# Transformer block: attention, then two groups of routed top-2 experts

A Trainium2 kernel in raw Bass, and a series of changes to it. Each change is traced through the code, then its result is given.

The first phase runs attention and routing, and lists each token's row, with a mark in column D naming its place in `dram["y"]`, in per-expert regions of `dram["rows"]`; the rows of the last batch are listed by `list_stage` in the second phase. The second phase runs NT = 159 tiles of 128 rows for each of NG = 2 groups, N = 318 in all. VectorE first works out, for each tile, its expert, its first row, and `again`, the count of leading rows that repeat an earlier tile or are blank, and go to `spare` rows. Then sp loads tiles into eight `x_rows` slots, PE, ACT and VectorE compute the expert, VectorE forms `spot` indices and copies results into six `y_rows` slots, and Pool scatters them with `place_y`. Counting semaphores order the engines; `s_placed` has one semaphore per `y_rows` slot.

## The inputs

The reference program's inputs, by name, type and shape:

~~~text
L0_attn_x: float32 [8, 1024, 256]
L0_attn_Wq: float32 [256, 256]
L0_attn_bq: float32 [256]
L0_attn_Wk: float32 [256, 256]
L0_attn_bk: float32 [256]
L0_attn_Wv: float32 [256, 256]
L0_attn_bv: float32 [256]
L0_attn_Wo: float32 [256, 256]
L0_attn_bo: float32 [256]
L0_ffn_router_w0: float32 [256, 32]
L0_ffn_wg0: float32 [32, 256, 128]
L0_ffn_wu0: float32 [32, 256, 128]
L0_ffn_wd0: float32 [32, 128, 256]
L0_ffn_router_w1: float32 [256, 32]
L0_ffn_wg1: float32 [32, 256, 128]
L0_ffn_wu1: float32 [32, 256, 128]
L0_ffn_wd1: float32 [32, 128, 256]
~~~

## The kernel

This version passes the check below. Parts that the changes do not touch are left out, as marked.

~~~python
import numpy as np
import concourse.bass as bass
from concourse import mybir
from contextlib import ExitStack
F32, BF16, I32, U32 = mybir.dt.float32, mybir.dt.bfloat16, mybir.dt.int32, mybir.dt.uint32
F32R = mybir.dt.float32r
ALU, ACT, AX = mybir.AluOpType, mybir.ActivationFunctionType, mybir.AxisListType
P = 128
L, D, H, DH = 1024, 256, 16, 16
DC = D // P
G = 4
HALF = 512
KC = L // P
UPB = H // G
STEPS = (L // HALF) * KC
SPB = UPB * STEPS
LEAD = STEPS + 10
NPART, NTERM = 2, 3
Q_RUNS, K_RUNS = ((0, 0, 1), (1, 0, 2)), ((0, 0, 2), (2, 0, 1))
ROWS = NTERM * DH
XROWS = ROWS + NPART
SIDE = P // 2
PAIRS_U = G // 2
STACK_DMAS = 2 * (len(Q_RUNS) + len(K_RUNS))
NSTK = 3
NBR, NAR, NPR = 3, 2, 3
VW = DH + 1
PV_LAG = 2
TOP12 = -4096
EPS = 1e-5
NE, HID, NG, TOPK = 32, 128, 2, 2
RSQRT_SEED = 0x5F3759DF
def n_tiles(tokens):
    return (tokens * TOPK + NE * (P - 1)) // P
def const_layout(tiles):
    at, out = 0, {}
    for name, width in (("ident", P), ("tri", P), ("iota", max(tiles, P)),
                        ("scan", NG * NE * KC), ("pid", 1), ("spots", TOPK)):
        out[name] = (at, width)
        at += width
    return out, at
# ... lines 42 to 60 left out
BLANK = 4
ROW = D + 1
NSET = 4
SPILL = 3 * P
LISTS = NG * TOPK
QUARTERS = 4
QUARTER = L // QUARTERS
HEADS = (0, 2, 1, 3)
MAX_STEPS, NORM_STEPS, TOP_STEPS, ROUTE_STEPS, RANK_STEPS = 2, 2 * KC + 13, 2 * KC * NG + 2, 8, 11
SPLIT_STEPS = 8
SPILL_STEPS = 5
def home(nb):
    return nb * L - 2 * P
def region(nb):
    return P + home(nb)
def list_rows(nb):
    return NE * region(nb) + 2 * SPILL
def scatter_rows(pool, source, g, kk, index, dram):
    return pool.indirect_dma_start(dram["rows"][g], bass.IndirectOffsetOnAxis(ap=index, axis=0), source, None)
def attention_phase(nc, nb, dram, keep, cols):
# ... lines 81 to 101 left out
    with ExitStack() as ctx:
        sb = lambda name, shape, dt=F32: ctx.enter_context(nc.sbuf_tensor(name + "_sb", shape, dt))
        ps = lambda name, shape: ctx.enter_context(nc.psum_tensor(name, shape, F32))
        sem = lambda name: ctx.enter_context(nc.semaphore(name))
# ... lines 106 to 188 left out
        def rotate(eng, b, c, which):
            at = pool_no[("split", (b, c))] + 3 * which
            n = b * DC + c
            f = feat[which]
            eng.wait_ge(s_bdrain, b_no[("QK"[which], b, c, QUARTERS - 1)] + 1)
            eng.wait_ge(s_swap, 16 * 2 * (2 * n + which + 1))
            eng.tensor_tensor(f[:, :], f[:, :], trig[:, 0, :], ALU.mult).then_inc(s_pool, 1)
            eng.tensor_tensor(swapped[:, :], swapped[:, :], trig[:, 1, :], ALU.mult).then_inc(s_pool, 1)
            eng.wait_ge(s_pool, at + 2)
            eng.tensor_tensor(f[:, :], f[:, :], swapped[:, :], ALU.add).then_inc(s_pool, 1)
        def lower(eng, b, c, which):
            n = b * DC + c
            eng.wait_ge(s_mask, 2 * n + which + 1)
            if n:
                eng.wait_ge(s_parts, 16 * 2 * n)
            eng.tensor_tensor(parts[which][:, 1, :], feat[which][:, :], parts[which][:, 0, :],
                              ALU.subtract).then_inc(s_pool, 1)
# ... lines 206 to 214 left out
        def norm_o(eng, b):
# ... lines 216 to 218 left out
            for c in range(DC):
                o = o_feat[b % 2][:, c, :]
                eng.tensor_tensor(o, o, o_den[:, c, :], ALU.mult).then_inc(s_pool, 1)
                eng.wait_ge(s_pool, at + 2 * c + 1)
                eng.tensor_scalar(o, o, bias[:, 2, c:c + 1], None, ALU.add).then_inc(s_pool, 1)
        def choose(pool, b):
            n = KC * NG
# ... lines 226 to 230 left out
            if b >= 2:
                pool.wait_ge(s_rank, RANK_STEPS * (b - 1))
            pool.tensor_scalar(keep["weight"][:, 0, :, tile], by(denom[:, :]), 0.5, None, ALU.mult).then_inc(s_route, 1)
            for kk in range(TOPK):
                pool.tensor_copy(keep["expert"][:, kk, :, half], by(top_idx[:, :, kk])).then_inc(s_route, 1)
# ... lines 236 to 238 left out
        def rank_sums(pool, b):
# ... lines 240 to 253 left out
            if b == nb - 1:
                pool.wait_ge(s_spill, SPILL_STEPS)
                pool.wait_ge(s_rank, at + 6)
                far = totals[:, :].rearrange("p (g t e) -> p g t e", g=NG, t=KC)
                pool.tensor_scalar(far, rr, float(region(nb)), None, ALU.is_ge).then_inc(s_rank, 1)
                pool.wait_ge(s_rank, at + 7)
                pool.tensor_tensor(far, far, keep["spill"][:, :, :].unsqueeze(2).to_broadcast([P, NG, KC, NE]),
# ... lines 261 to 269 left out
        def _(sp):
# ... lines 271 to 282 left out
            def parts_out(b, c, which):
                sp.wait_ge(s_pool, pool_no[("split", (b, c))] + 7 + which)
                sp.wait_ge(s_mask, 2 * (b * DC + c) + which + 1)
                sp.dma_start(dram["parts"][b * DC + c, which].rearrange("t p l -> p t l"),
                             parts[which][:, :, :]).then_inc(s_parts, 16)
            def stack(u):
# ... lines 289 to 291 left out
                if u >= NSTK:
                    sp.wait_ge(s_bfill, b_no[("S", STEPS * (u - NSTK + 1) - 1, HEADS[-1])] + 1)
                sp.wait_ge(s_ones, 2 * NSTK)
                for stk, which, runs in ((q_stack, 0, Q_RUNS), (k_stack, 1, K_RUNS)):
                    src = dram["parts"][b * DC + c, which].rearrange("t (r j) l -> (t r) j l", j=2 * G)
                    for side in range(2):
                        head = (g % 2) * G + side
                        for term, part, n in runs:
                            lo = side * SIDE + term * DH
                            sp.dma_start(stk[u % NSTK][lo:lo + n * DH, :, :],
                                         src[part * DH:(part + n) * DH, head:head + G - 1:2, :]
                                         ).then_inc(s_stack[u % NSTK], 16)
            def max_row(u):
                sp.wait_ge(s_bdrain, b_no[("M", u)] + 1)
# ... lines 306 to 323 left out
            def den_in(b):
                sp.wait_ge(s_oraw, 16 * (G + 1) * UPB * (b + 1))
                if b:
                    sp.wait_ge(s_recip, b)
                    sp.wait_ge(s_den, 16 * (2 + H) * b)
                sp.dma_start(den[:, :], dram["den"][b].rearrange("h (a l) -> (h a) l", a=P // H)).then_inc(s_den, 16)
# ... lines 330 to 332 left out
                if b:
                    sp.wait_ge(s_pool, norm_o_done(b - 1))
                sp.wait_ge(s_den, 16 * ((2 + H) * b + 2))
                for h in range(H):
                    lo = h % (P // DH) * DH
                    sp.dma_start(o_den[lo:lo + DH, h * DH // P, :],
                                 dram["inv"][b, h:h + 1, :].to_broadcast([DH, L])).then_inc(s_den, 16)
            def blank(i):
                g, at = divmod(i * BLANK, NE)
                rows = dram["rows"][g][0:NE * region(nb), :].rearrange("(e r) w -> r e w", e=NE)
                if i == 0:
                    sp.wait_ge(s_ones, 2 * NSTK + 4)
                if at == 0:
                    spill = dram["rows"][g][NE * region(nb):, :].rearrange("(e r) w -> r e w", e=2)
                    sp.dma_start(spill[0:P], keep["blank"][:, :].unsqueeze(1).to_broadcast([P, 2, ROW])).then_inc(s_blank, 16)
                sp.dma_start(rows[0:P, at:at + BLANK, :], keep["blank"][:, :].unsqueeze(1).to_broadcast([P, BLANK, ROW])
                             ).then_inc(s_blank, 16)
            def next_x(b):
                sp.wait_ge(s_bfill, max(b_no[("K", b - 1, 1, QUARTERS - 1)], b_no[("V", b - 1, KC - 1)]) + 1)
                sp.dma_start(x_t[:, :, :], dram["x_t"][b]).then_inc(s_xt, 16)
            def residual(b):
                if b:
                    sp.wait_ge(s_x1, 16 * b)
                    sp.wait_ge(s_bfill, b_no[("T", b - 1, KC // 2 - 1)] + 1)
                sp.dma_start(y[:, :, :], dram["x"][b]).then_inc(s_y, 16)
            def x1_out(b):
                sp.wait_ge(s_scaled, KC * (b + 1))
                sp.dma_start(dram["x1"][b * L:(b + 1) * L, :].rearrange("(t p) d -> p t d", p=P),
                             y[:, :, :]).then_inc(s_x1, 16)
            def stage_in(b, t):
                m = b * KC + t
                sp.wait_ge(s_x1, 16 * (b + 1))
                if m >= 2:
                    sp.wait_ge(s_list[t % 2], 16 * LISTS * (m // 2))
                sp.dma_start(stage[t % 2][:, :, 0:D], dram["x1"][m * P:(m + 1) * P, :].unsqueeze(1).to_broadcast([P, TOPK, D])
                             ).then_inc(s_stage[t % 2], 16)
# ... lines 369 to 398 left out
        def _(pool):
            for i in range(NSTK):
                for n, lo in enumerate((SIDE // 2, SIDE + SIDE // 2)):
                    pool.memset(k_stack[i][lo:lo + SIDE // 2, :, :], -1.0).then_inc(s_ones, 1)
            pool.wait_ge(s_ones, 2 * NSTK)
            pool.memset(v_sb[0][:, :], 1.0).then_inc(s_ones, 1)
            pool.wait_ge(s_ones, 2 * NSTK + 1)
            pool.memset(v_sb[1][:, :], 1.0).then_inc(s_ones, 1)
            pool.wait_ge(s_ones, 2 * NSTK + 2)
            pool.memset(ones_bf[:, :], 1.0).then_inc(s_ones, 1)
            pool.wait_ge(s_ones, 2 * NSTK + 3)
            pool.memset(keep["blank"][:, :], 0.0).then_inc(s_ones, 1)
            pool.wait_ge(s_ones, 2 * NSTK + 4)
            pool.wait_ge(s_par, 16 * 9)
            for _, name, args in pool_order:
# ... lines 414 to 431 left out
                elif name == "list":
# ... lines 433 to 438 left out
                    pool.wait_ge(s_stage[t % 2], 16 * (m // 2 + 1))
                    pool.tensor_copy(rows[:, :, D:ROW].bitcast(I32), keep["place"][:, :, m:m + 1]).then_inc(s_marked, 1)
                    pool.wait_ge(s_marked, m + 1)
                    for n, (g, kk) in enumerate((g, kk) for g in range(NG) for kk in range(TOPK)):
# ... lines 443 to 445 left out
        def _(act):
            filled = [0]
            def arrived():
                filled[0] += 1
                act.wait_ge(s_bfill, filled[0])
                return ps_b[(filled[0] - 1) % NBR]
# ... lines 452 to 459 left out
            def values(b, i):
                src = arrived()
                if b >= 2:
                    act.wait_ge(s_pv, SPB * (b - 1))
                act.activation(v_sb[b % 2][:, i * H * VW:(i + 1) * H * VW].rearrange("p (h d) -> p h d", d=VW)[:, :, 0:DH],
                               src[:, 0:D].rearrange("p (h d) -> p h d", d=DH), ACT.Copy).then_inc(s_bdrain, 1)
            def columns(b, i):
                src = arrived()
                act.wait_ge(s_parts, 16 * 2 * min((b + 2) * DC + 1, nb * DC))
                if i == 0 and b == nb - 1:
                    act.wait_ge(s_afill, a_no[("L", b - 1, KC // 2 - 1)] + 1)
                act.activation(x1_t[:, 2 * i:2 * i + 2, :, :], src[:, :].rearrange("p (a b c) -> p a b c", a=2, b=DC),
                               ACT.Copy).then_inc(s_bdrain, 1)
            def maxima_rows(u):
                src = arrived()
                if u:
                    act.wait_ge(s_mrow, 16 * 2 * NPART * u)
                act.activation(max_rows[:, :], src[0:G * KC * NPART, 0:P], ACT.Copy).then_inc(s_bdrain, 1)
            for t in range(first, steps_end):
                if 0 <= t < n_steps:
                    for j in HEADS:
# ... lines 481 to 483 left out
                        act.activation(probs[t % NPR][:, j, :], src[:, :], ACT.Exp,
                                       scale=float(DH) ** -0.5).then_inc(s_bdrain, 1)
                n = t - PV_LAG
                if 0 <= n < n_steps and n % KC == KC - 1:
# ... lines 488 to 512 left out
        def _(pe):
            b_next, a_next = [0], [0]
            def b_tile():
                n = b_next[0]
                b_next[0] += 1
                if n >= NBR:
                    pe.wait_ge(s_bdrain, n - NBR + 1)
                return ps_b[n % NBR]
            def a_tile():
                n = a_next[0]
                a_next[0] += 1
                if n >= NAR:
                    pe.wait_ge(s_adrain, n - NAR + 1)
                return ps_a[n % NAR]
# ... lines 527 to 536 left out
            def values(b, i):
                out = b_tile()
                for dc in range(DC):
                    ins = pe.matmul(out[:, 0:D], x_t[:, dc, i * P:(i + 1) * P], w_v[:, dc, :],
                                    start=dc == 0, stop=dc == DC - 1)
                ins.then_inc(s_bfill, 1)
# ... lines 543 to 550 left out
            def maxima_rows(u):
                out = b_tile()
                pe.wait_ge(s_max, MAX_STEPS * (u + 1))
                pe.transpose(out[0:G * KC * NPART, 0:P], max_parts[:, :, :, :].rearrange("p s i n -> p (s i n)"),
                             con("ident")).then_inc(s_bfill, 1)
            def project_out(b, i):
                out = a_tile()
# ... lines 558 to 588 left out
            def score(ta, side, kh, out):
                u, i = divmod(ta, STEPS)
                if i == 0 and kh == 0 and side == 1:
                    pe.wait_ge(s_stack[u % NSTK], 16 * STACK_DMAS * (u // NSTK + 1))
                jj, qt = divmod(i, KC)
                lo = side * SIDE
# ... lines 595 to 599 left out
            def pv(t):
# ... lines 601 to 613 left out
                ins.then_inc(s_pv, 1)
            pe.wait_ge(s_ones, 2 * NSTK + 3)
            pe.wait_ge(s_set, NSET)
            for t in range(first, steps_end):
                ta = t + LEAD
# ... lines 619 to 645 left out
        def _(vec):
            filled = [0]
            def arrived():
                filled[0] += 1
                vec.wait_ge(s_afill, filled[0])
                return ps_a[(filled[0] - 1) % NAR]
            def add_heads(b, i):
                src = arrived()
                vec.wait_ge(s_pool, pool_no[("bias_y", (b,))] + 1)
                vec.tensor_tensor(y[:, i, :], src[:, 0, 0:D], y[:, i, :], ALU.add).then_inc(s_adrain, 1)
            def take_logits(b, i):
                src = arrived()
                n = 2 * NG * NE
                vec.tensor_copy(logits[:, 2 * NG * i:2 * NG * (i + 1), :],
                                src[:, 0, 0:n].rearrange("p (a e) -> p a e", e=NE)).then_inc(s_adrain, 1)
            def take_counts(b):
                src = arrived()
                vec.tensor_copy(totals[:, :].rearrange("p (g e t) -> p g t e", g=NG, t=KC),
                                src[:, 0, :].rearrange("p (g t e) -> p g t e", g=NG, t=KC)).then_inc(s_rank, 1)
                vec.tensor_copy(rank_of[:, :], src[:, 1, :]).then_inc(s_adrain, 1)
# ... lines 666 to 675 left out
            def split_upper(b, c, which):
                upper(vec, b, c, which)
                yield 0
            def recip(b):
                vec.wait_ge(s_den, 16 * ((2 + H) * b + 1))
                vec.reciprocal(den[:, :], den[:, :]).then_inc(s_recip, 1)
                yield 6
# ... lines 683 to 697 left out
            def top2(b):
# ... lines 699 to 701 left out
                for i in range(n):
                    vec.max(top_val[:, i, :], logits[:, i, :]).then_inc(s_top, 1)
                    yield 1
                vec.wait_ge(s_top, at + n)
# ... lines 706 to 713 left out
            def route(b):
                n = KC * NG
                at = ROUTE_STEPS * b
                vec.wait_ge(s_eexp, b + 1)
                vec.tensor_reduce(denom[:, :], exps[:, 0:n * NE].rearrange("p (a e) -> p a e", e=NE), AX.X, ALU.add).then_inc(s_route, 1)
                yield 6
                vec.wait_ge(s_route, at + 1)
# ... lines 721 to 731 left out
            def ranks(b):
                at = RANK_STEPS * b
                vec.wait_ge(s_rank, at + 1)
                vec.wait_ge(s_adrain, a_no[("R", b)] + 1)
                vec.tensor_tensor_scan(incl[:, :], con("scan"), totals[:, :], 0.0, ALU.mult, ALU.add).then_inc(s_rank, 1)
                yield 6
            def spill():
                number = con("iota")[:, 1:NE + 1].unsqueeze(1).to_broadcast([P, NG, NE])
                move = keep["spill"]
                vec.wait_ge(s_rank, RANK_STEPS * (nb - 1) + 5)
                vec.scalar_tensor_tensor(move[:, :, :], keep["count"][:, :, :], float(region(nb)), number, ALU.is_gt, ALU.mult).then_inc(s_spill, 1)
                yield 1
                vec.wait_ge(s_spill, 1)
                vec.tensor_reduce(spilling[:, :], move[:, :, :], AX.X, ALU.max).then_inc(s_spill, 1)
                yield 1
                vec.wait_ge(s_spill, 2)
                vec.tensor_tensor(move[:, :, :], number, spilling[:, :].unsqueeze(2).to_broadcast([P, NG, NE]), ALU.is_equal).then_inc(s_spill, 1)
                yield 1
                vec.wait_ge(s_spill, 3)
                vec.tensor_scalar(move[:, :, :], move[:, :, :], float(SPILL), float((NE + 1) * region(nb) - home(nb)), ALU.mult, ALU.add).then_inc(s_spill, 1)
                yield 1
                vec.wait_ge(s_spill, 4)
                vec.scalar_tensor_tensor(move[:, :, :], number, float(-region(nb)), move[:, :, :], ALU.mult, ALU.add).then_inc(s_spill, 1)
                yield 1
            def ranks_of_choices(b):
# ... lines 757 to 760 left out
                vec.wait_ge(s_rank, at + 8)
                vec.tensor_reduce(keep["rank"][:, 0, :, half], ii, AX.X, ALU.add).then_inc(s_rank, 1)
                yield 6
                vec.tensor_reduce(keep["rank"][:, 1, :, half], rr, AX.X, ALU.add).then_inc(s_rank, 1)
                yield 6
                vec.wait_ge(s_rank, at + 10)
# ... lines 767 to 781 left out
            def between(t):
                room = 4 if 0 <= t + LEAD < n_steps else 1 << 30
                while True:
# ... lines 785 to 787 left out
                    chore = min(ready, key=lambda x: (x[1] != 0, x[0]))
                    cost = next(chore[2], None)
                    if cost is None:
                        chores.remove(chore)
                    else:
                        room -= cost
            vec.wait_ge(s_par, 16 * 9)
            vec.memset(keep["count"][:, :, :], float(P)).then_inc(s_set, 1)
            for kk in range(TOPK):
                vec.tensor_scalar(keep["place"][:, kk, :], con("iota")[:, 0:nb * KC], float(TOPK * P), con("spots")[:, kk:kk + 1],
                                  ALU.mult, ALU.add).then_inc(s_set, 1)
            vec.tensor_copy(tri_bf[:, :], con("tri")).then_inc(s_set, 1)
            vec.wait_ge(s_set, NSET)
            for which in range(2):
                rotate(vec, 0, 0, which)
                upper(vec, 0, 0, which)
            for which in range(2):
                lower(vec, 0, 0, which)
            for t in range(first, steps_end):
                if t == n_steps + 7:
                    vec.wait_ge(s_pool, pool_no[("norm_o", (nb - 1,))])
                    norm_o(vec, nb - 1)
                ta = t + LEAD
                if 0 <= ta < n_steps:
                    u, i = divmod(ta, STEPS)
                    if i == 0 and u >= 2:
                        vec.wait_ge(s_max, MAX_STEPS * (u - 1))
                    for k in range(2):
                        src = arrived()
                        vec.tensor_reduce(maxima[u % 2][:, 1 - k, i:i + 1], src[:, :, :].rearrange("p a q -> p (a q)"), AX.X,
                                          ALU.max).then_inc(s_adrain, 1)
                between(t)
                for name, *args in a_jobs.get(t, []):
# ... lines 821 to 829 left out
def inverse_root(vec, s_done, at, var, rstd, half_var, scratch):
    vec.tensor_scalar(half_var[:, :], var, EPS, None, ALU.add).then_inc(s_done, 1)
    yield 1
    vec.wait_ge(s_done, at + 1)
    vec.tensor_scalar(rstd[:, :].bitcast(I32), half_var[:, :].bitcast(I32), 1, None, ALU.arith_shift_right).then_inc(s_done, 1)
    yield 1
    vec.wait_ge(s_done, at + 2)
    vec.tensor_scalar(rstd[:, :].bitcast(I32), rstd[:, :].bitcast(I32), -1.0, float(RSQRT_SEED), ALU.mult, ALU.add).then_inc(s_done, 1)
    yield 1
    for i in range(3):
# ... lines 840 to 865 left out
def host_arrays(inp, nb):
# ... lines 867 to 869 left out
    out = {
# ... lines 871 to 876 left out
        "bias": np.ascontiguousarray(np.stack([inp["attn_bq"][by_dim], inp["attn_bk"][by_dim], inp["attn_bv"]])
                                     .reshape(3, DC, P).transpose(2, 0, 1)),
        "bo_row": np.ascontiguousarray(np.broadcast_to(inp["attn_bo"][None, :], (P, D))),
        "router": chunks(np.concatenate([inp["ffn_router_w0"], inp["ffn_router_w1"]], axis=1)),
    }
    out["consts"], out["trig"] = tables(n_tiles(nb * L))
    by_chunk = lambda w: w.reshape(NE, DC, P, HID).transpose(2, 0, 1, 3)
    for g in range(NG):
        out[f"w_gu{g}"] = np.ascontiguousarray(np.stack([by_chunk(inp[f"ffn_wg{g}"]), by_chunk(inp[f"ffn_wu{g}"])], axis=3))
        out[f"w_d{g}"] = np.ascontiguousarray(inp[f"ffn_wd{g}"].transpose(1, 0, 2))
    return out
def expert_phase(nc, nb, dram, keep, cols):
    tokens = nb * L
    NT = n_tiles(tokens)
    TT = nb * KC
    N = NG * NT
    NXG, NXT, NY, NBK = 8, 3, 6, 4
    NSP = 2 * NY
    WCHUNK = 4
    WE = NE // WCHUNK
    SLOTS = NE + WE
    OWNER_STEPS = 27
    CUT_STEPS = OWNER_STEPS + 1 + 2 * (1 + NG)
    BACK_FROM, ADD_LAG = 6, 5
    def backs_at(n):
        span = NT - BACK_FROM - ADD_LAG - 3
        part = lambda i: min(TT, max(0, i) * TT // span)
        return range(part(n - NT - BACK_FROM), part(n - NT - BACK_FROM + 1))
    with ExitStack() as ctx:
        sb = lambda name, shape, dt=F32: ctx.enter_context(nc.sbuf_tensor(name + "_sb", shape, dt))
        ps = lambda name, shape: ctx.enter_context(nc.psum_tensor(name, shape, F32))
        sem = lambda name: ctx.enter_context(nc.semaphore(name))
        consts = keep["consts"]
        con = lambda name: consts[:, cols[name][0]:cols[name][0] + cols[name][1]]
        w_gu = [sb(f"w_gu{g}", [P, NE * DC * 2 * HID]) for g in range(NG)]
        w_d = sb("w_d", [P, SLOTS * D])
# ... lines 913 to 924 left out
        NB = len(last)
        cut = lambda y, at, n: y_rows[y][:, at:at + n]
        per_expert = lambda x: x.rearrange("p (g e) -> p g e", g=NG)
        n_int, n_fl, ends, ones_ne = (per_expert(cut(0, i * NG * NE, NG * NE)) for i in range(4))
        n_int = n_int.bitcast(I32)
        below = cut(1, 0, 2 * NG * NE).rearrange("p (h g e) -> p h g e", h=2, g=NG)
        first, held, moved = (cut(1, 2 * NG * NE + 2 * NG * i, 2 * NG).rearrange("p (h g) -> p h g", h=2) for i in range(3))
        again = cut(2, 4 * NG + 4, 2 * NG).rearrange("p (h g) -> p h g", h=2)
        spare_at = cut(2, 6 * NG + 4, 2)
        ones = cut(5, 0, P)
        owner = cut(2, 0, 4 * NG).rearrange("p (w h g) -> p w h g", w=2, h=2)
        tile_id = cut(2, 4 * NG, 2).unsqueeze(2)
        tiles_cut = [cut(3 + h, 0, 2 * P).rearrange("p (g n) -> p g n", g=NG) for h in range(2)]
        owner_row = sb("owner_row", [4 * NG, P], I32)
        spare = sb("spare", [P, 2, NG, P])
        spot = [sb(f"spot{i}", [P, 1], I32) for i in range(NSP)]
        flat = x_cols[0][:, :, :].rearrange("p c q -> p (c q)")
        stats2 = flat[:, 0:2 * KC * 6].rearrange("p (b t s) -> p b t s", b=2, s=6)
        mean_var2 = flat[:, 12 * KC:16 * KC].rearrange("p (b t s) -> p b t s", b=2, s=2)
        rstd2, half_var2, newton2, shift2 = (flat[:, (16 + 2 * i) * KC:(18 + 2 * i) * KC].rearrange("p (b t) -> p b t", b=2)
                                             for i in range(4))
        ps_x = [ps(f"ps_x{i}", [P, 2 * DC, P]) for i in range(2)]
        ps_g = [ps(f"ps_g{i}", [P, 512]) for i in range(2)]
        ps_h = ps("ps_h", [P, 512])
        ps_y = [ps(f"ps_y{i}", [P, 512]) for i in range(2)]
        ps_id = ps("ps_id", [P, 512])
        s_wgu = [[sem(f"w_gu_in{g}_{c}") for c in range(WCHUNK)] for g in range(NG)]
        s_wd = [[sem(f"w_d_in{g}_{c}") for c in range(WCHUNK)] for g in range(NG)]
        s_route = sem("routing_step")
        s_tab, s_owner = sem("owners_transposed"), sem("owners_ready")
        s_cut, s_spare, s_spot = sem("cuts_ready"), sem("spare_places"), sem("spot_made")
        s_x = [sem(f"x_rows_in{i}") for i in range(NXG)]
        s_xt, s_xc = sem("x_transposed"), sem("x_cols_made")
# ... lines 958 to 969 left out
        def load_weights(sp, g, c):
            w = DC * 2 * HID
            sp.dma_start(w_gu[g][:, c * WE * w:(c + 1) * WE * w],
                         dram[f"w_gu{g}"][:, c * WE:(c + 1) * WE].rearrange("p e c s h -> p (e c s h)")).then_inc(s_wgu[g][c], 16)
        def load_down(sp, g, c):
            at = down_at(g) + c * WE * D
            sp.dma_start(w_d[:, at:at + WE * D],
                         dram[f"w_d{g}"][:, c * WE:(c + 1) * WE].rearrange("p e d -> p (e d)")).then_inc(s_wd[g][c], 16)
        def weights_at(i):
            return [i // WE] if i % WE == 0 and i < NE else []
        W0_FIRST = 2
        W0_AT = [2 * c for c in range(WCHUNK - W0_FIRST)]
        W1_AT = [40 + 8 * c for c in range(WCHUNK)]
        def placed(eng, n):
            eng.wait_ge(s_placed[n % NY], 16 * (n // NY + 1))
        def list_used(eng, m):
            eng.wait_ge(s_listed[m % NBK], 16 * TOPK * (m // NBK + 1))
        def load_stage(sp, m):
            n = (nb - 1) * KC + m % KC
            if m >= NBK:
                list_used(sp, m - NBK)
            sp.dma_start(back[m % NBK][:, :, 0:D], dram["x1"][n * P:(n + 1) * P, :].unsqueeze(1).to_broadcast([P, TOPK, D])
                         ).then_inc(s_stage[m % NBK], 16)
        def load_rows(sp, n):
# ... lines 994 to 1000 left out
            if n >= NXG:
                sp.wait_ge(s_xt, n - NXG + 1)
                sp.wait_ge(s_spot, n - NXG + 1)
            row = 2 * NG + (i // P) * NG + g
            at = sp.value_load(owner_row[row:row + 1, i % P:i % P + 1], min_val=0, max_val=list_rows(nb) - P)
            sp.dma_start(x_rows[n % NXG][:, :], dram["rows"][g][bass.ds(at, P), :]).then_inc(s_x[n % NXG], 16)
        def stored(eng, g):
            for i in range(NY):
                placed(eng, NT * (g + 1) - 1 - i)
        def load_last(sp, t):
            if t >= NB:
                sp.wait_ge(s_add, TOPK * TT + t - NB + 1)
            sp.dma_start(last[t % NB],
                         dram["y"][1][t * P * TOPK:(t + 1) * P * TOPK, :].rearrange("(p k) d -> p k d", k=TOPK)
                         ).then_inc(s_last[t % NB], 16)
        @block.sync
        def _(sp):
# ... lines 1018 to 1029 left out
            for n in range(N):
# ... lines 1031 to 1039 left out
                if n == W1_AT[-1] + 8:
                    load_down(sp, 1, 0)
                if n == NT - NXG + 2:
                    sp.wait_ge(s_down, NT)
                    for c in range(1, WCHUNK):
                        load_down(sp, 1, c)
            stored(sp, 1)
            for t in range(TT):
                load_last(sp, t)
        @block.gpsimd
        def _(pool):
            def place_y(n):
                pool.wait_ge(s_yr, n + 1)
                pool.indirect_dma_start(dram["y"][n // NT],
                                        bass.IndirectOffsetOnAxis(ap=spot[n % NSP][:, :], axis=0),
                                        y_rows[n % NY][:, :], None).then_inc(s_placed[n % NY], 16)
            def list_stage(m):
                g, t = divmod(m, KC)
                n = (nb - 1) * KC + t
                at = (nb - 1) % 2 * KC + t
                rows = back[m % NBK]
                pool.wait_ge(s_stage[m % NBK], 16 * (m // NBK + 1))
                pool.tensor_copy(rows[:, :, D:ROW].bitcast(I32), keep["place"][:, :, n:n + 1]).then_inc(s_marked, 1)
                pool.wait_ge(s_marked, m + 1)
                for kk in range(TOPK):
                    scatter_rows(pool, rows[:, kk, :], g, kk, keep["listed"][:, kk, g, at:at + 1], dram).then_inc(s_listed[m % NBK], 16)
            for m in range(KC):
# ... lines 1067 to 1076 left out
        def _(act):
            def columns(n):
                act.wait_ge(s_xt, n + 1)
                if n - NXT + 1 > 0:
                    act.wait_ge(s_gu, n - NXT + 1)
                act.activation(x_cols[n % NXT][:, :, :], ps_x[n % 2][:, 0:DC, :], ACT.Copy).then_inc(s_xc, 1)
            def load_back(t):
                if t == 0:
                    act.wait_ge(s_gu, NT)
                    stored(act, 0)
                    for m in range(NG * KC - NBK, NG * KC):
# ... lines 1088 to 1105 left out
            def weigh(t):
                act.wait_ge(s_last[t % NB], 16 * (t // NB + 1))
                act.activation(last[t % NB][:, 1, :], last[t % NB][:, 1, :], ACT.Copy,
                               scale=keep["weight"][:, 1, 1, t:t + 1]).then_inc(s_half, 1)
# ... lines 1110 to 1126 left out
        def _(pe):
            def owners():
                pe.wait_ge(s_route, OWNER_STEPS)
                pe.transpose(ps_id[0:4 * NG, 0:P], cut(2, 0, 4 * NG), con("ident")).then_inc(s_tab, 1)
            def transpose_x(n):
                pe.wait_ge(s_x[n % NXG], 16 * (n // NXG + 1))
                if n - 1 > 0:
                    pe.wait_ge(s_xc, n - 1)
                for dc in range(DC):
                    ins = pe.transpose(ps_x[n % 2][:, dc, :], x_rows[n % NXG][:, dc * P:(dc + 1) * P], con("ident"))
                ins.then_inc(s_xt, 1)
# ... lines 1138 to 1149 left out
            def transpose_h(n):
                pe.wait_ge(s_hid, n + 1)
                if n > 0:
                    pe.wait_ge(s_htc, n)
                pe.transpose(ps_h[:, 0:P], hidden[n % 2][:, :], con("ident")).then_inc(s_ht, 1)
            def down(n, e):
                g, i = divmod(n, NT)
# ... lines 1157 to 1163 left out
            def cuts():
                pe.wait_ge(s_owner, 1)
                pe.wait_ge(s_route, CUT_STEPS)
                for h in range(2):
                    ins = pe.matmul(ps_id[:, h * 2 * P:(h + 1) * 2 * P], ones[:, :], cut(3 + h, 0, 2 * P), start=True, stop=True)
                ins.then_inc(s_cut, 1)
# ... lines 1170 to 1188 left out
        def _(vec):
            done = [0]
            def step(ins, chained=True):
                ins.then_inc(s_route, 1)
                done[0] += 1
                if chained:
                    vec.wait_ge(s_route, done[0])
            def owners():
# ... lines 1197 to 1199 left out
                ids = tile_id[:, :, :].to_broadcast([P, 2, NG])
                step(vec.memset(ones_ne[:, :, :], 1.0), chained=False)
                step(vec.tensor_scalar(n_int[:, :, :], held_by, float(P + 1), -1.0, ALU.max, ALU.add))
                step(vec.tensor_scalar(n_int[:, :, :], n_int[:, :, :], 7, None, ALU.arith_shift_right))
                step(vec.tensor_copy(n_fl[:, :, :], n_int[:, :, :]))
                for g in range(NG):
                    ins = vec.tensor_tensor_scan(ends[:, g, :], ones_ne[:, g, :], n_fl[:, g, :], 0.0, ALU.mult, ALU.add)
                    step(ins, chained=g == NG - 1)
                for hi in range(2):
                    step(vec.tensor_scalar(tile_id[:, hi, :], con("pid"), float(hi * P), None, ALU.add), chained=hi == 1)
                step(vec.tensor_tensor(below[:, :, :, :], each(ends[:, :, :]), of_tile(ids), ALU.is_le))
                step(vec.tensor_reduce(owner[:, 0, :, :], below[:, :, :, :], AX.X, ALU.add))
                step(vec.tensor_scalar(owner[:, 0, :, :], owner[:, 0, :, :], float(NE - 1), None, ALU.min))
                step(vec.tensor_tensor(below[:, :, :, :], below[:, :, :, :], each(n_fl[:, :, :]), ALU.mult))
                step(vec.tensor_reduce(first[:, :, :], below[:, :, :, 0:NE - 1], AX.X, ALU.add))
                step(vec.tensor_tensor(below[:, :, :, :],
                                       con("iota")[:, 0:NE].unsqueeze(1).unsqueeze(1).to_broadcast([P, 2, NG, NE]),
                                       of_tile(owner[:, 0, :, :]), ALU.is_equal))
                step(vec.tensor_tensor(below[:, :, :, :], below[:, :, :, :], each(held_by), ALU.mult))
                step(vec.tensor_reduce(held[:, :, :], below[:, :, :, :], AX.X, ALU.add))
                step(vec.tensor_tensor(below[:, :, :, :],
                                       con("iota")[:, 0:NE].unsqueeze(1).unsqueeze(1).to_broadcast([P, 2, NG, NE]),
                                       of_tile(owner[:, 0, :, :]), ALU.is_equal))
                step(vec.tensor_tensor(below[:, :, :, :], below[:, :, :, :], each(keep["spill"][:, :, :]), ALU.mult))
                step(vec.tensor_reduce(moved[:, :, :], below[:, :, :, :], AX.X, ALU.add))
                step(vec.tensor_tensor(first[:, :, :], ids, first[:, :, :], ALU.subtract))
                step(vec.tensor_scalar(first[:, :, :], first[:, :, :], float(P), float(2 * P), ALU.mult, ALU.add))
                step(vec.tensor_tensor(held[:, :, :], first[:, :, :], held[:, :, :], ALU.min))
                step(vec.scalar_tensor_tensor(moved[:, :, :], held[:, :, :], float(region(nb)), moved[:, :, :], ALU.is_gt, ALU.mult))
                step(vec.tensor_tensor(again[:, :, :], first[:, :, :], held[:, :, :], ALU.subtract))
                step(vec.tensor_tensor(first[:, :, :], held[:, :, :], moved[:, :, :], ALU.add))
                step(vec.scalar_tensor_tensor(owner[:, 1, :, :], owner[:, 0, :, :], float(region(nb)), first[:, :, :],
                                              ALU.mult, ALU.add))
                step(vec.tensor_scalar(owner[:, 1, :, :], owner[:, 1, :, :], float(-P), None, ALU.add))
            owners()
            assert done[0] == OWNER_STEPS, done[0]
            vec.wait_ge(s_tab, 1)
            vec.tensor_copy(owner_row[:, :], ps_id[0:4 * NG, 0:P]).then_inc(s_owner, 1)
            def spares():
                step(vec.memset(ones[:, :], 1.0), chained=False)
                for h in range(2):
                    step(vec.tensor_scalar(spare_at[:, h:h + 1], con("pid"), float(tokens * TOPK + h * P * P), None, ALU.add), chained=False)
                    for g in range(NG):
                        step(vec.tensor_scalar(tiles_cut[h][:, g, :], con("ident"), again[:, h, g:g + 1], None, ALU.mult),
                             chained=False)
                assert done[0] == CUT_STEPS, done[0]
                vec.wait_ge(s_route, CUT_STEPS)
                for h in range(2):
                    for g in range(NG):
                        step(vec.tensor_scalar(spare[:, h, g, :], con("iota")[:, 0:P], float(P), spare_at[:, h:h + 1], ALU.mult, ALU.add),
                             chained=(h, g) == (1, NG - 1))
                vec.wait_ge(s_cut, 1)
                flat = spare[:, :, :, :].rearrange("p h g n -> p (h g n)")
                vec.scalar_tensor_tensor(flat.bitcast(I32), ps_id[:, :], con("pid"), flat, ALU.is_gt, ALU.mult).then_inc(s_spare, 1)
            spares()
            vec.wait_ge(s_spare, 1)
            def tile_work(n):
                if n < N:
                    vec.wait_ge(s_silu, n + 1)
                    if n - 1 > 0:
                        vec.wait_ge(s_ht, n - 1)
                    g, i = divmod(n, NT)
                    if n >= NSP:
                        placed(vec, n - NSP)
                    vec.tensor_tensor(spot[n % NSP][:, :], x_rows[n % NXG][:, D:ROW].bitcast(I32),
                                      spare[:, i // P, g, i % P:i % P + 1].bitcast(I32), ALU.max).then_inc(s_spot, 1)
                    vec.tensor_tensor(hidden[n % 2][:, :], gate[n % 2][:, :], ps_g[n % 2][:, HID:2 * HID],
                                      ALU.mult).then_inc(s_hid, 1)
                if 1 <= n <= N:
                    m = n - 1
                    vec.wait_ge(s_ht, m + 1)
                    if m - 1 > 0:
                        vec.wait_ge(s_down, m - 1)
                    vec.tensor_copy(hidden_t[m % 2][:, :], ps_h[:, 0:P]).then_inc(s_htc, 1)
                if 2 <= n:
                    m = n - 2
                    vec.wait_ge(s_down, m + 1)
                    if m >= NY:
                        placed(vec, m - NY)
                    vec.tensor_copy(y_rows[m % NY][:, :], ps_y[m % 2][:, 0:D]).then_inc(s_yr, 1)
            def add_first(t):
                vec.wait_ge(s_back[t % NBK], 16 * 2 * (t // NBK + 1))
                for kk in range(TOPK):
                    if kk:
                        vec.wait_ge(s_add, TOPK * t + kk)
                    vec.scalar_tensor_tensor(acc[:, t, :], back[t % NBK][:, kk, 0:D], keep["weight"][:, kk, 0, t:t + 1], acc[:, t, :],
                                             ALU.mult, ALU.add).then_inc(s_add, 1)
            for n in range(N + 2):
                tile_work(n)
                for t in backs_at(n - ADD_LAG):
                    add_first(t)
# ... lines 1291 to 1305 left out
            def statistics(t):
                b, i = divmod(t, KC)
                vec.wait_ge(s_add, TOPK * TT + t + 1)
                vec.bn_stats(stats2[:, b % 2, i, :], acc[:, t, :]).then_inc(s_stat, 1)
# ... lines 1310 to 1325 left out
def build(nc, nb, a):
    tokens = nb * L
    cols, width = const_layout(n_tiles(tokens))
    with ExitStack() as ctx:
        sb = lambda name, shape, dt=F32: ctx.enter_context(nc.sbuf_tensor(name + "_sb", shape, dt))
        keep = {
# ... lines 1332 to 1337 left out
            "consts": sb("consts", [P, width]),
            "blank": sb("blank", [P, ROW]),
            "place": sb("place", [P, TOPK, nb * KC], I32),
            "s_list": [ctx.enter_context(nc.semaphore(f"rows_listed{i}")) for i in range(2)],
            "s_out": ctx.enter_context(nc.semaphore("out_written")),
        }
        dram = dict(a)
        dram["parts"] = nc.dram_tensor("parts_dram", [nb * DC, 2, NPART, P, L], F32, kind="Internal").ap()
        dram["den"] = nc.dram_tensor("den_dram", [nb, H, L], F32, kind="Internal").ap()
        dram["inv"] = nc.dram_tensor("inv_dram", [nb, H, L], F32, kind="Internal").ap()
        dram["x1"] = nc.dram_tensor("x1_dram", [tokens, D], F32, kind="Internal").ap()
        dram["rows"] = [nc.dram_tensor(f"rows_dram{g}", [list_rows(nb), ROW], F32, kind="Internal").ap() for g in range(NG)]
        dram["y"] = [nc.dram_tensor(f"y_dram{g}", [tokens * TOPK + n_tiles(tokens) * P, D], F32, kind="Internal").ap() for g in range(NG)]
        attention_phase(nc, nb, dram, keep, cols)
        expert_phase(nc, nb, dram, keep, cols)
def kernel(**inputs):
    import concourse.bacc as bacc
    from concourse.bass_utils import run_bass_kernel_spmd
    arrays = host_arrays({name[3:]: np.asarray(v) for name, v in inputs.items()}, 8)
    nb = arrays["x"].shape[0]
    nc = bacc.Bacc("TRN2", target_bir_lowering=False, num_devices=1)
    args = {name: nc.dram_tensor(name, v.shape, mybir.dt.from_np(v.dtype), kind="ExternalInput").ap()
            for name, v in arrays.items()}
    args["out"] = nc.dram_tensor("out", (nb, L, D), F32, kind="ExternalOutput").ap()
    build(nc, nb, args)
    return run_bass_kernel_spmd(nc, [arrays], core_ids=[0]).results[0]["out"]
~~~

## The check

Each version is built for the chip and then run in the instruction-level simulator with its race detector on. The run must end, and the outputs must be finite and agree with the reference within bounds. A version can fail by a data race (a PSUM bank conflict among them), a semaphore race, a deadlock, NaN or inf, wrong values, a read of memory that it has not written, or a refusal by the build. The simulator fills memory that was never written with NaN and refuses most reads of bytes that still belong to an earlier tile.

## Change 1, to the kernel above

~~~diff
--- before.py
+++ after.py
@@ -1211,7 +1211,7 @@
                 step(vec.tensor_reduce(owner[:, 0, :, :], below[:, :, :, :], AX.X, ALU.add))
                 step(vec.tensor_scalar(owner[:, 0, :, :], owner[:, 0, :, :], float(NE - 1), None, ALU.min))
                 step(vec.tensor_tensor(below[:, :, :, :], below[:, :, :, :], each(n_fl[:, :, :]), ALU.mult))
-                step(vec.tensor_reduce(first[:, :, :], below[:, :, :, 0:NE - 1], AX.X, ALU.add))
+                step(vec.tensor_reduce(first[:, :, :], below[:, :, :, :], AX.X, ALU.add))
                 step(vec.tensor_tensor(below[:, :, :, :],
                                        con("iota")[:, 0:NE].unsqueeze(1).unsqueeze(1).to_broadcast([P, 2, NG, NE]),
                                        of_tile(owner[:, 0, :, :]), ALU.is_equal))
@@ -1223,9 +1223,10 @@
                 step(vec.tensor_tensor(below[:, :, :, :], below[:, :, :, :], each(keep["spill"][:, :, :]), ALU.mult))
                 step(vec.tensor_reduce(moved[:, :, :], below[:, :, :, :], AX.X, ALU.add))
                 step(vec.tensor_tensor(first[:, :, :], ids, first[:, :, :], ALU.subtract))
+                step(vec.scalar_tensor_tensor(moved[:, :, :], first[:, :, :], float(home(nb) // P), moved[:, :, :],
+                                              ALU.is_ge, ALU.mult))
                 step(vec.tensor_scalar(first[:, :, :], first[:, :, :], float(P), float(2 * P), ALU.mult, ALU.add))
                 step(vec.tensor_tensor(held[:, :, :], first[:, :, :], held[:, :, :], ALU.min))
-                step(vec.scalar_tensor_tensor(moved[:, :, :], held[:, :, :], float(region(nb)), moved[:, :, :], ALU.is_gt, ALU.mult))
                 step(vec.tensor_tensor(again[:, :, :], first[:, :, :], held[:, :, :], ALU.subtract))
                 step(vec.tensor_tensor(first[:, :, :], held[:, :, :], moved[:, :, :], ALU.add))
                 step(vec.scalar_tensor_tensor(owner[:, 1, :, :], owner[:, 0, :, :], float(region(nb)), first[:, :, :],
~~~

The change sums all NE experts' tile counts into `first` and masks `moved` by `first` against `home(nb) // P` instead of by clamped `held` against `region(nb)`. Two things are to be checked: whether tiles past the last expert's end write no place of `dram["y"]` that a real tile writes, and whether the new mask keeps `moved` exactly for tiles whose rows lie in the spill area.

Call all tiles of a group T, between 128 and 159. For an id past T, `owner[:, 0, :, :]` is cut to 31 and all 32 entries of `below` are set, so the full sum is T and `first` restarts at 0, 1, 2. `held` and `again` come out as for expert 31's own tiles, so tile T + k loads the rows and marks of that expert's tile k and stores to the same real places. The twins stand as far apart as expert 31 has tiles; 16384 rows over 32 experts average 512, four tiles.

Store m waits for a copy that waited on `placed(vec, m - NY)`, so only stores six or more back are sure to have landed. The Trainium skill (DMA: Bandwidth & Descriptors) states that two DMAs through one engine are not ordered. The twin writes to `dram["y"]` race. Their bytes are equal, so either order would leave the same values.

The mask holds: a real tile has `first` >= 62 exactly when its end passes 8064, and a past tile's `first` is at most 158 - 128 = 30.

Verdict: it fails with a data race.

Result: the version failed with a data race.

~~~text
RaceCondition: Single-core race (core 0)
WRITE(y_dram0) without proper synchronization with prior op WRITE(y_dram0) that updates y_placed2 to 384, but this WRITE only waited on y_placed2 >= 368. Both are SDMA packets (numbered per (queue, engine) ring, over the whole run, in the order their producers registered them): prior is packet #396 on SWDGE queue 0 (qPoolDynamic) engine 0; current is packet #400 on SWDGE queue 0 (qPoolDynamic) engine 0: same ring (engine 0), but no packet from #396 up to (not including) #400 carries DMB or WB, and a bit on the later packet itself orders nothing before it. Remedy: DMB or WB on the earlier packe [cut]
[cut]
~~~

## Change 2, to the kernel above

~~~diff
--- before.py
+++ after.py
@@ -1258,11 +1258,6 @@
                     vec.wait_ge(s_silu, n + 1)
                     if n - 1 > 0:
                         vec.wait_ge(s_ht, n - 1)
-                    g, i = divmod(n, NT)
-                    if n >= NSP:
-                        placed(vec, n - NSP)
-                    vec.tensor_tensor(spot[n % NSP][:, :], x_rows[n % NXG][:, D:ROW].bitcast(I32),
-                                      spare[:, i // P, g, i % P:i % P + 1].bitcast(I32), ALU.max).then_inc(s_spot, 1)
                     vec.tensor_tensor(hidden[n % 2][:, :], gate[n % 2][:, :], ps_g[n % 2][:, HID:2 * HID],
                                       ALU.mult).then_inc(s_hid, 1)
                 if 1 <= n <= N:
@@ -1347,7 +1342,7 @@
         dram["inv"] = nc.dram_tensor("inv_dram", [nb, H, L], F32, kind="Internal").ap()
         dram["x1"] = nc.dram_tensor("x1_dram", [tokens, D], F32, kind="Internal").ap()
         dram["rows"] = [nc.dram_tensor(f"rows_dram{g}", [list_rows(nb), ROW], F32, kind="Internal").ap() for g in range(NG)]
-        dram["y"] = [nc.dram_tensor(f"y_dram{g}", [tokens * TOPK + n_tiles(tokens) * P, D], F32, kind="Internal").ap() for g in range(NG)]
+        dram["y"] = [nc.dram_tensor(f"y_dram{g}", [tokens * TOPK + P, D], F32, kind="Internal").ap() for g in range(NG)]
         attention_phase(nc, nb, dram, keep, cols)
         expert_phase(nc, nb, dram, keep, cols)
 def kernel(**inputs):
~~~

The change removes the `spot` computation, with its `placed` wait and `s_spot` increment, from `tile_work`, and shrinks the spare rows of `dram["y"]` to P. Two things are to be checked: whether every row index `place_y` uses is written and lies inside `dram["y"]`, and whether the `s_spot` wait in `load_rows` can still be met.

`place_y(n)` takes its row indices from `spot[n % NSP][:, :]`, and the only printed line that writes `spot` is the removed `vec.tensor_tensor`. `place_y(0)` waits for `s_yr` >= 1, which the copy into `y_rows[0]` raises in `tile_work(2)`. That call needs `s_silu` at 3, `s_ht` at 2 and `s_down` at 1, and ACT runs `columns(3)` before its third gate, so its waits reach no tile past tile 3. Pool then issues the indirect DMA with 128 index words that nothing has written. On a chip the rows whose stale bytes point inside the 16512 rows of `dram["y"]` would go wherever those bytes point.

`load_rows` waits on `s_spot` only when `n >= NXG`. Loads 0 to 7 go out, and load 8 waits for `s_spot` >= 1, which no printed line now raises, so sp parks there for good. That is a second fault. It shows only once every engine is idle, while the waits before the scatter of tile 0 concern four of the eight loaded tiles, so the unwritten read is met first.

Verdict: it reads memory that it has not written, or goes out of bounds.

Result: the version read memory that it had not written, or went out of bounds.

~~~text
RuntimeError: Attempt to read data for sbuf tensor spot0_sb (id: 101) accessed memory that's uninitialized
~~~

## Change 3, to the kernel above

This one passes the check and is taken as given; a later change starts from it.

~~~diff
--- before.py
+++ after.py
@@ -891,7 +891,6 @@
     TT = nb * KC
     N = NG * NT
     NXG, NXT, NY, NBK = 8, 3, 6, 4
-    NSP = 2 * NY
     WCHUNK = 4
     WE = NE // WCHUNK
     SLOTS = NE + WE
@@ -937,7 +936,7 @@
         tiles_cut = [cut(3 + h, 0, 2 * P).rearrange("p (g n) -> p g n", g=NG) for h in range(2)]
         owner_row = sb("owner_row", [4 * NG, P], I32)
         spare = sb("spare", [P, 2, NG, P])
-        spot = [sb(f"spot{i}", [P, 1], I32) for i in range(NSP)]
+        spot = [sb(f"spot{i}", [P, 1], I32) for i in range(NY)]
         flat = x_cols[0][:, :, :].rearrange("p c q -> p (c q)")
         stats2 = flat[:, 0:2 * KC * 6].rearrange("p (b t s) -> p b t s", b=2, s=6)
         mean_var2 = flat[:, 12 * KC:16 * KC].rearrange("p (b t s) -> p b t s", b=2, s=2)
@@ -1051,7 +1050,7 @@
             def place_y(n):
                 pool.wait_ge(s_yr, n + 1)
                 pool.indirect_dma_start(dram["y"][n // NT],
-                                        bass.IndirectOffsetOnAxis(ap=spot[n % NSP][:, :], axis=0),
+                                        bass.IndirectOffsetOnAxis(ap=spot[n % NY][:, :], axis=0),
                                         y_rows[n % NY][:, :], None).then_inc(s_placed[n % NY], 16)
             def list_stage(m):
                 g, t = divmod(m, KC)
@@ -1211,7 +1210,7 @@
                 step(vec.tensor_reduce(owner[:, 0, :, :], below[:, :, :, :], AX.X, ALU.add))
                 step(vec.tensor_scalar(owner[:, 0, :, :], owner[:, 0, :, :], float(NE - 1), None, ALU.min))
                 step(vec.tensor_tensor(below[:, :, :, :], below[:, :, :, :], each(n_fl[:, :, :]), ALU.mult))
-                step(vec.tensor_reduce(first[:, :, :], below[:, :, :, 0:NE - 1], AX.X, ALU.add))
+                step(vec.tensor_reduce(first[:, :, :], below[:, :, :, :], AX.X, ALU.add))
                 step(vec.tensor_tensor(below[:, :, :, :],
                                        con("iota")[:, 0:NE].unsqueeze(1).unsqueeze(1).to_broadcast([P, 2, NG, NE]),
                                        of_tile(owner[:, 0, :, :]), ALU.is_equal))
@@ -1223,9 +1222,10 @@
                 step(vec.tensor_tensor(below[:, :, :, :], below[:, :, :, :], each(keep["spill"][:, :, :]), ALU.mult))
                 step(vec.tensor_reduce(moved[:, :, :], below[:, :, :, :], AX.X, ALU.add))
                 step(vec.tensor_tensor(first[:, :, :], ids, first[:, :, :], ALU.subtract))
+                step(vec.scalar_tensor_tensor(moved[:, :, :], first[:, :, :], float(home(nb) // P), moved[:, :, :],
+                                              ALU.is_ge, ALU.mult))
                 step(vec.tensor_scalar(first[:, :, :], first[:, :, :], float(P), float(2 * P), ALU.mult, ALU.add))
                 step(vec.tensor_tensor(held[:, :, :], first[:, :, :], held[:, :, :], ALU.min))
-                step(vec.scalar_tensor_tensor(moved[:, :, :], held[:, :, :], float(region(nb)), moved[:, :, :], ALU.is_gt, ALU.mult))
                 step(vec.tensor_tensor(again[:, :, :], first[:, :, :], held[:, :, :], ALU.subtract))
                 step(vec.tensor_tensor(first[:, :, :], held[:, :, :], moved[:, :, :], ALU.add))
                 step(vec.scalar_tensor_tensor(owner[:, 1, :, :], owner[:, 0, :, :], float(region(nb)), first[:, :, :],
@@ -1259,9 +1259,9 @@
                     if n - 1 > 0:
                         vec.wait_ge(s_ht, n - 1)
                     g, i = divmod(n, NT)
-                    if n >= NSP:
-                        placed(vec, n - NSP)
-                    vec.tensor_tensor(spot[n % NSP][:, :], x_rows[n % NXG][:, D:ROW].bitcast(I32),
+                    if n >= NY:
+                        placed(vec, n - NY)
+                    vec.tensor_tensor(spot[n % NY][:, :], x_rows[n % NXG][:, D:ROW].bitcast(I32),
                                       spare[:, i // P, g, i % P:i % P + 1].bitcast(I32), ALU.max).then_inc(s_spot, 1)
                     vec.tensor_tensor(hidden[n % 2][:, :], gate[n % 2][:, :], ps_g[n % 2][:, HID:2 * HID],
                                       ALU.mult).then_inc(s_hid, 1)
~~~

## Change 4, on top of change 3

~~~diff
--- before.py
+++ after.py
@@ -1274,8 +1274,6 @@
                 if 2 <= n:
                     m = n - 2
                     vec.wait_ge(s_down, m + 1)
-                    if m >= NY:
-                        placed(vec, m - NY)
                     vec.tensor_copy(y_rows[m % NY][:, :], ps_y[m % 2][:, 0:D]).then_inc(s_yr, 1)
             def add_first(t):
                 vec.wait_ge(s_back[t % NBK], 16 * 2 * (t // NBK + 1))
~~~

The change removes the `placed(vec, m - NY)` wait before the copy into `y_rows`. Two things are to be checked: whether the `placed(vec, n - NY)` wait ahead of the `spot` write already covers the store from the `y_rows` slot being overwritten, and whether that cover holds for the final two `tile_work` calls, where `n < N` is false.

The copy into `y_rows[m % NY]` runs in `tile_work(m + 2)`. Slot m % 6 was last read by store m - 6. Two calls earlier on the same queue, `tile_work(m)` ran `placed(vec, n - NY)` with n = m before its `spot` write: the same semaphore, `s_placed[m % NY]`, and the same count, 16 * ((m - 6) // 6 + 1). The semaphore only rises, and VectorE takes its instructions in order, so the removed wait was already satisfied wherever it stood. The next store from that slot is store m, and it waits for this very copy. For m < 6 neither line waits, and no earlier store has used the slot.

In the final two calls n is 318 and 319, and the `spot` branch is skipped. They copy m = 316 and 317. `tile_work(316)` and `tile_work(317)` both had n < N, and waited on stores 310 and 311, which are exactly m - 6, each at count 832. The cover was taken before the branch stopped running, so every order of the version it starts from remains.

Verdict: it passes the check.

Result: the version passed the check.

## Change 5, to the kernel above

~~~diff
--- before.py
+++ after.py
@@ -1274,8 +1274,6 @@
                 if 2 <= n:
                     m = n - 2
                     vec.wait_ge(s_down, m + 1)
-                    if m >= NY:
-                        placed(vec, m - NY)
                     vec.tensor_copy(y_rows[m % NY][:, :], ps_y[m % 2][:, 0:D]).then_inc(s_yr, 1)
             def add_first(t):
                 vec.wait_ge(s_back[t % NBK], 16 * 2 * (t // NBK + 1))
~~~

The change removes the `placed(vec, m - NY)` wait before the copy into `y_rows`, leaving the `placed(vec, n - NSP)` wait ahead of the `spot` write. Two things are to be checked: whether a remaining wait orders the store of tile `m - NY` before its `y_rows` slot is overwritten, and whether each `spot` slot stays unchanged until `place_y` has read it.

The copy of tile m runs in `tile_work(m + 2)`. The remaining `placed(vec, n - NSP)` in that call names store m + 2 - 12 = m - 10, while slot m % 6 of `y_rows` may still be read by store m - 6. For m = 6 to 9 the call has n < 12 and runs no `placed` wait; for m = 10 it waits on store 0, while slot 4 was read by store 4. The copy's own wait, `s_down` >= m + 1, concerns PE's matmul. Pool waits for `s_yr` before it issues a store, but for m = 10 no printed wait brings store 4's completion back to VectorE before the copy. The copy therefore overwrites `y_rows` while the DMA may still be reading it, and a chip could scatter the new tile's rows to the old tile's places.

`spot` has 12 slots, and its write waits on store n - 12, the slot's last reader. With the copy unguarded, stores n - 12 and n - 6 can be in flight together on one `s_placed` semaphore; the Trainium skill (DMA: Bandwidth & Descriptors) says a shared count can then pass early. That second fault needs stores n - 12 and n - 6 in flight together; the `y_rows` overwrite needs only store m - 6 to be late.

Verdict: it fails with a data race.

Result: the version failed with a data race.

~~~text
RaceCondition: Single-core race (core 0)
WRITE(y_rows4_sb) without proper synchronization with prior op READ(y_rows4_sb) that updates y_placed4 to 16, but this WRITE only waited on y_placed4 >= 0. The prior op is SDMA packets on SWDGE queue 0 (qPoolDynamic) engines 0,1,2,3,4,5,6,7,8,9,10,11,12,13,14,15 (#252 on engine 0).
Prior Instruction I-30248 :  PL DMACopy out=[dt.float32@y_dram0_set:[[256, 36736], [1, 256]]] in=[dt.float32@y_rows4_sb_set:[[256, 128], [1, 256]], dt.int32@spot4_sb_set:[[1, 128], [1, 1]], R[Pool_last_index_30246]] queue=qPoolDynamic mode=Copy oob_is_err=True cce_op=AluOpType.bypass single_packet=False ant_dge_precooked=False  update:S[y_placed4]+=16
[cut]
~~~

## Change 6, on top of change 4

~~~diff
--- before.py
+++ after.py
@@ -1210,7 +1210,7 @@
                 step(vec.tensor_reduce(owner[:, 0, :, :], below[:, :, :, :], AX.X, ALU.add))
                 step(vec.tensor_scalar(owner[:, 0, :, :], owner[:, 0, :, :], float(NE - 1), None, ALU.min))
                 step(vec.tensor_tensor(below[:, :, :, :], below[:, :, :, :], each(n_fl[:, :, :]), ALU.mult))
-                step(vec.tensor_reduce(first[:, :, :], below[:, :, :, :], AX.X, ALU.add))
+                step(vec.tensor_reduce(first[:, :, :], below[:, :, :, 0:NE - 1], AX.X, ALU.add))
                 step(vec.tensor_tensor(below[:, :, :, :],
                                        con("iota")[:, 0:NE].unsqueeze(1).unsqueeze(1).to_broadcast([P, 2, NG, NE]),
                                        of_tile(owner[:, 0, :, :]), ALU.is_equal))
~~~

The change makes `first` sum only the first NE - 1 experts' tile counts again, leaving the mask on `moved` taken from unclamped `first`. Two things are to be checked: whether tiles past the last expert's end get an `again` that sends all their rows to `spare`, and whether the mask leaves `moved` zero for every tile whose clamped `held` stays within the region.

Let expert 31 have c rows in n31 tiles, starting at tile S. For an id past the end, all of `below` is set, the 31-expert sum gives S, and `first` is k = id - S >= n31. Scaled, it is 128k + 256; `held` is clamped to 128 + c; `again` is 128(k + 1) - c, at least 128 because 128 * n31 >= c. Every partition is below that, so `ALU.is_gt` keeps all 128 `spare` values. Those start at 16384, above every place, so `ALU.max` picks them, and each tile id has its own 128 spare rows out of 159 * 128.

A real tile with k <= 61 ends at or before 8064, and the mask zeroes `moved`; a real tile with k >= 62 has c > 7936, so its `held` is past 8064. For a past tile, 16384 rows need at least 128 tiles, so S >= 128 - n31 and k <= 30 + n31. Reaching 62 takes over 3968 rows in expert 31, against an average of 512, where k is at most 34. `moved` is zero there, and the tile reads the last 128 rows of a written list.

Verdict: it passes the check.

Result: the version passed the check.

## Change 7, on top of change 4

~~~diff
--- before.py
+++ after.py
@@ -1222,10 +1222,9 @@
                 step(vec.tensor_tensor(below[:, :, :, :], below[:, :, :, :], each(keep["spill"][:, :, :]), ALU.mult))
                 step(vec.tensor_reduce(moved[:, :, :], below[:, :, :, :], AX.X, ALU.add))
                 step(vec.tensor_tensor(first[:, :, :], ids, first[:, :, :], ALU.subtract))
-                step(vec.scalar_tensor_tensor(moved[:, :, :], first[:, :, :], float(home(nb) // P), moved[:, :, :],
-                                              ALU.is_ge, ALU.mult))
                 step(vec.tensor_scalar(first[:, :, :], first[:, :, :], float(P), float(2 * P), ALU.mult, ALU.add))
                 step(vec.tensor_tensor(held[:, :, :], first[:, :, :], held[:, :, :], ALU.min))
+                step(vec.scalar_tensor_tensor(moved[:, :, :], held[:, :, :], float(region(nb)), moved[:, :, :], ALU.is_gt, ALU.mult))
                 step(vec.tensor_tensor(again[:, :, :], first[:, :, :], held[:, :, :], ALU.subtract))
                 step(vec.tensor_tensor(first[:, :, :], held[:, :, :], moved[:, :, :], ALU.add))
                 step(vec.scalar_tensor_tensor(owner[:, 1, :, :], owner[:, 0, :, :], float(region(nb)), first[:, :, :],
~~~

The change masks `moved` by clamped `held` against `region(nb)` again, instead of by `first` before the clamp, and leaves `first` summing all NE experts. Two things are to be checked: whether the mask selects exactly the tiles whose rows lie in the spill area, and whether tiles past the last expert's end write no place of `dram["y"]` that a real tile writes.

Take a real tile k of an expert with c rows, so c > 128k (or both are 0, for an empty expert's one tile). Its end is 128k + 256 and `held` is min(128k + 256, 128 + c). With k <= 61 the end is at most 8064, and `ALU.is_gt` against `region(nb)` = 8064 gives 0. With k >= 62 both terms exceed 8064, and it gives 1; the new rows of those tiles are the ones that `rank_sums` picks with `ALU.is_ge` 8064. For a past tile the full sum leaves `first` at most 158 - 128 = 30, so `held` is at most 4096 and `moved` is 0. The old test against 62 gave the same value for each of these tiles.

`again` takes `first` and `held`, neither of which the diff alters, so each tile's places stay put. A past tile can repeat expert 31's tile k, n31 tiles back; 512 rows on average make four. For m below 316, `placed(vec, n - NY)` in `tile_work(m + 2)` puts store m after store m - 4 has landed. At that distance the twin writes are ordered; their addresses, bytes and waits are in any case those of the passing version it starts from.

Verdict: it passes the check.

Result: the version passed the check.

## Change 8, to the kernel above

~~~diff
--- before.py
+++ after.py
@@ -1223,9 +1223,10 @@
                 step(vec.tensor_tensor(below[:, :, :, :], below[:, :, :, :], each(keep["spill"][:, :, :]), ALU.mult))
                 step(vec.tensor_reduce(moved[:, :, :], below[:, :, :, :], AX.X, ALU.add))
                 step(vec.tensor_tensor(first[:, :, :], ids, first[:, :, :], ALU.subtract))
+                step(vec.scalar_tensor_tensor(moved[:, :, :], first[:, :, :], float(home(nb) // P), moved[:, :, :],
+                                              ALU.is_ge, ALU.mult))
                 step(vec.tensor_scalar(first[:, :, :], first[:, :, :], float(P), float(2 * P), ALU.mult, ALU.add))
                 step(vec.tensor_tensor(held[:, :, :], first[:, :, :], held[:, :, :], ALU.min))
-                step(vec.scalar_tensor_tensor(moved[:, :, :], held[:, :, :], float(region(nb)), moved[:, :, :], ALU.is_gt, ALU.mult))
                 step(vec.tensor_tensor(again[:, :, :], first[:, :, :], held[:, :, :], ALU.subtract))
                 step(vec.tensor_tensor(first[:, :, :], held[:, :, :], moved[:, :, :], ALU.add))
                 step(vec.scalar_tensor_tensor(owner[:, 1, :, :], owner[:, 0, :, :], float(region(nb)), first[:, :, :],
~~~

The change masks `moved` by `first` against `home(nb) // P` before the clamp, instead of by clamped `held` against `region(nb)`. Two things are to be checked: whether both tests agree for every real tile, including one clamped back across the region's end, and whether tiles past the last expert's end get a row start in `owner` that is inside written rows.

Here `home(nb) // P` is 62 and `region(nb)` is 8064. A real tile k of an expert with c rows has c > 128k (or both are 0, for an empty expert's one tile) and `held` = min(128k + 256, 128 + c). For k <= 61 `held` is at most 8064, and both tests give 0. For k >= 62, c > 7936, so `held` exceeds 8064 and both give 1. That includes tile 62 clamped back across 8064: its spill rows start at `held` - 8064, and the 8192 - `held` rows below spill row 128 are the blanked `spill[0:P]`. That count is its `again`, so they go to `spare`.

A past tile keeps the 31-expert sum S, so k = id - S, `held` is 128 + c of expert 31, and `again` is at least 128. At least 128 tiles hold 16384 rows, so k <= 30 + n31, where n31 is that expert's tile count. An average 512 rows give four tiles and k <= 34; only 32 tiles or more, over 3968 rows, reach 62. `moved` is 0, the start is 31 * 8064 + c, and 128 blanked or listed rows follow.

Verdict: it passes the check.

Result: the version passed the check.
